# A change to a kernel

A Trainium2 kernel in Tile for eight cores. Each change is traced through the code before it is run; then its result is given, and at the end why.

## The inputs

From the reference program:

~~~python
kernel_name = 'mk_adaln_d1_jaxref_r4_b2df3d'
~~~

The reference program's inputs, by name, type and shape, before any split over the cores:

~~~text
L0_attn_x: bfloat16 [2, 2048, 256]
L0_attn_Wq: bfloat16 [256, 256]
L0_attn_bq: bfloat16 [256]
L0_attn_Aq: bfloat16 [8, 256]
L0_attn_Bq: bfloat16 [256, 8]
L0_attn_Wk: bfloat16 [256, 256]
L0_attn_bk: bfloat16 [256]
L0_attn_Ak: bfloat16 [8, 256]
L0_attn_Bk: bfloat16 [256, 8]
L0_attn_Wv: bfloat16 [256, 256]
L0_attn_bv: bfloat16 [256]
L0_attn_Av: bfloat16 [8, 256]
L0_attn_Bv: bfloat16 [256, 8]
L0_attn_Wo: bfloat16 [256, 256]
L0_attn_bo: bfloat16 [256]
L0_attn_Ao: bfloat16 [8, 256]
L0_attn_Bo: bfloat16 [256, 8]
L0_ffn_gate_w: bfloat16 [8, 256]
L0_ffn_shared_gate: bfloat16 [512, 256]
L0_ffn_shared_up: bfloat16 [512, 256]
L0_ffn_shared_down: bfloat16 [256, 512]
L0_ffn_r_gate: bfloat16 [8, 512, 256]
L0_ffn_r_up: bfloat16 [8, 512, 256]
L0_ffn_r_down: bfloat16 [8, 256, 512]
L0_c: bfloat16 [2, 256]
L0_wmod: bfloat16 [256, 1536]
~~~

## The kernel

This version passes the check below.

~~~python
import numpy as np
import concourse.bass as bass
import concourse.tile as tile
from concourse import mybir
dt = mybir.dt
AF = mybir.ActivationFunctionType
OP = mybir.AluOpType
F32, F16, BF, I32 = dt.float32, dt.float16, dt.bfloat16, dt.int32
KAPPA = 3.6
EPS = 1e-5
SQRT_MAGIC = 532487669.0
NQ = 128
NB = 3
def input_shard_spec():
    return {"L0_attn_x": ("core_a", None, None), "L0_c": ("core_a", None)}
def _constants():
    c = np.zeros((128, 4 * 128 + 2), np.float32)
    c[:, 0:128] = np.eye(128)
    for r in range(4):
        a = 32 * r
        c[a : a + 16, 128 + a + 16] = 1.0
        c[a : a + 16, 256 + a : 256 + a + 16] = KAPPA * KAPPA
        c[a + 16, 384 + a : 384 + a + 32] = 1.0
        c[a + 16, 512] = 1.0
        c[a + 16, 513] = -1.0
    return c.astype(mybir.dt.np(BF))
def kernel(tc: tile.TileContext, ins: dict, outs: list) -> None:
    nc = tc.nc
    P = "L0_attn_"
    x_d = ins[P + "x"]
    out_d = outs[0]
    PS = bass.MemoryType.PSUM
    with (
        nc.allow_low_precision(reason="16-bit operands of matmuls"),
        tc.tile_pool(name="sb", bufs=1) as sb,
        tc.tile_pool(name="pp", bufs=4) as pp,
        tc.tile_pool(name="psS", bufs=2, space=PS) as psS,
        tc.tile_pool(name="psA", bufs=1, space=PS) as psA,
        tc.tile_pool(name="psM", bufs=1, space=PS) as psM,
    ):
        pro_cm = tc.tile_pool(name="pro", bufs=1)
        pro = pro_cm.__enter__()
        pid = nc.sync.partition_id()
        X = [pro.tile([128, 4, 256], BF, name=f"X{j}") for j in range(4)]
        for j in range(4):
            src = x_d[0, bass.ds(((pid + j) % 4) * 512, 512), :]
            nc.sync.dma_start(X[j][:], src.rearrange("(t p) d -> p t d", p=128))
        cc_ = pro.tile([128, 2], BF, name="cc_")
        nc.scalar.dma_start(cc_[:], ins["L0_c"][0, :].rearrange("(t p) -> p t", p=128))
        W = {n: pro.tile([128, 2, 256], BF, name="W" + n) for n in "kqvo"}
        def load_w(eng, n):
            eng.dma_start(W[n][:], ins[P + "W" + n][:, :].rearrange("(t p) c -> p t c", p=128))
        wmod = pro.tile([128, 2, 1536], BF, name="wmod")
        wm_src = ins["L0_wmod"][:, :].rearrange("(t p) c -> p t c", p=128)
        load_w(nc.scalar, "k")
        load_w(nc.scalar, "q")
        nc.scalar.dma_start(wmod[:, :, 0:512], wm_src[:, :, 0:512])
        nc.scalar.preload_act_table_set("exp_and_others")
        load_w(nc.sync, "v")
        nc.sync.dma_start(wmod[:, :, 512:1536], wm_src[:, :, 512:1536])
        load_w(nc.sync, "o")
        tab = sb.tile([128, 514], BF, name="tab")
        nc.gpsimd.dma_start(tab[:], nc.inline_tensor(_constants(), name="cst_tab")[:])
        idb, s1, kmask = tab[:, 0:128], tab[:, 128:256], tab[:, 256:384]
        A, B = {}, {}
        for n in "kqvo":
            A[n] = pro.tile([8, 256], BF, name="A" + n)
            B[n] = pro.tile([128, 2, 8], BF, name="B" + n)
        def load_ab(n):
            nc.gpsimd.dma_start(B[n][:], ins[P + "B" + n][:, :].rearrange("(t p) c -> p t c", p=128))
            nc.gpsimd.dma_start(A[n][:], ins[P + "A" + n][:, :])
        def row(n):
            t = pro.tile([1, 16, 32], BF, name="row" + n)
            nc.vector.memset(t[:], 0.0)
            nc.gpsimd.dma_start(t[:, :, 0:16], ins[P + n][:].rearrange("(o h d) -> o h d", o=1, d=16))
            return t[:].rearrange("o h d -> o (h d)")
        load_ab("k")
        load_ab("q")
        bq_row = row("bq")
        load_ab("v")
        load_ab("o")
        bv_row = row("bv")
        bo_bc = pro.tile([128, 256], BF, name="bo_bc")
        nc.gpsimd.dma_start(bo_bc[:], ins[P + "bo"][:].partition_broadcast(128))
        gwn = pro.tile([8, 256], BF, name="gwn")
        nc.gpsimd.dma_start(gwn[:], ins["L0_ffn_gate_w"][:, :])
        wgT = sb.tile([128, 2, 4608], BF, name="wgT")
        wuT = sb.tile([128, 2, 4608], BF, name="wuT")
        wdT = sb.tile([128, 4, 2304], BF, name="wdT")
        for dst, rn, sn in ((wgT, "r_gate", "shared_gate"), (wuT, "r_up", "shared_up")):
            nc.sync.dma_start_transpose(dst[:, :, 4096:4608], ins["L0_ffn_" + sn][:, :])
            nc.sync.dma_start_transpose(dst[:, :, 0:4096], ins["L0_ffn_" + rn][:, :, :].rearrange("e f h -> (e f) h"))
        nc.sync.dma_start_transpose(wdT[:, :, 2048:2304], ins["L0_ffn_shared_down"][:, :])
        nc.sync.dma_start_transpose(wdT[:, :, 0:2048], ins["L0_ffn_r_down"][:, :, :].rearrange("e h f -> (e h) f"))
        wkT = pro.tile([128, 2, 16, 32], F16, name="wkT")
        wqT = pro.tile([128, 2, 16, 32], F16, name="wqT")
        wks = pro.tile([128, 2, 16, 32], F16, name="wks")
        for t in (wkT, wqT, wks):
            nc.vector.memset(t[:], 0.0)
        ones = sb.tile([128, 128], BF, name="ones")
        nc.vector.memset(ones[:], 1.0)
        V = [sb.tile([128, 4, 16, 32], BF, name=f"V{j}") for j in range(4)]
        for j in range(4):
            nc.gpsimd.memset(V[j][:, :, :, 16:32], 0.0)
            nc.gpsimd.memset(V[j][:, :, :, 16:17], 1.0)
        mhalf = sb.tile([128, 4], F32, name="mhalf")
        nc.gpsimd.memset(mhalf[:], -0.5)
        id16 = sb.tile([128, 128], F16, name="id16")
        nc.vector.tensor_copy(id16[:], idb)
        sgn = sb.tile([128, 2], F32, name="sgn")
        nc.vector.tensor_copy(sgn[:], tab[:, 512:514])
        kone, qneg = sgn[:, 0:1], sgn[:, 1:2]
        selF = sb.tile([128, 128], F32, name="selF")
        th = pro.tile([128, 2], F32, name="th")
        nc.scalar.activation(th[:], cc_[:], AF.Tanh, scale=0.5)
        sc2 = pro.tile([128, 2], F16, name="sc2")
        nc.vector.scalar_tensor_tensor(out=sc2[:], in0=th[:], scalar=1.0, in1=cc_[:], op0=OP.add, op1=OP.mult)
        T2 = psS.tile([128, NB, 512], F32, name="T2", tag="S")
        def mod_cols(mp, ms):
            for k, m in enumerate(ms):
                for h in range(2):
                    for t in range(2):
                        nc.tensor.matmul(
                            mp[:, 2 * k + h : 2 * k + h + 1],
                            wmod[:, t, 256 * m + 128 * h : 256 * m + 128 * h + 128],
                            sc2[:, t : t + 1],
                            start=(t == 0),
                            stop=(t == 1),
                            skip_group_check=True,
                        )
        mod_cols(T2[:, 1, :], (0, 1))
        sa = sb.tile([128, 2], F32, name="sa")
        ca1 = sb.tile([128, 2], F32, name="ca1")
        ca2 = sb.tile([128, 2], F32, name="ca2")
        nc.vector.tensor_scalar(out=sa[:], in0=T2[:, 1, 0:2], scalar1=0.5, scalar2=None, op0=OP.mult)
        nc.vector.tensor_scalar(out=ca1[:], in0=T2[:, 1, 2:4], scalar1=0.5, scalar2=1.0, op0=OP.mult, op1=OP.add)
        nc.vector.tensor_mul(ca2[:], ca1[:], ca1[:])
        def lora_bt(n, bp):
            for t in range(2):
                nc.tensor.matmul(bp[:, 128 * t : 128 * t + 128], B[n][:, t, :], idb, start=True, stop=True, skip_group_check=True)
            bt = pro.tile([8, 256], BF, name="bt" + n)
            nc.vector.tensor_scalar(out=bt[:], in0=bp, scalar1=2.0, scalar2=None, op0=OP.mult)
            return bt
        def wT(n, bt, o):
            for cc in range(2):
                for ot in range(2):
                    oo = o[:, cc, 128 * ot : 128 * ot + 128]
                    nc.tensor.matmul(oo, W[n][:, ot, 128 * cc : 128 * cc + 128], idb, start=True, stop=False, skip_group_check=True)
                    nc.tensor.matmul(oo, A[n][:, 128 * cc : 128 * cc + 128], bt[:, 128 * ot : 128 * ot + 128], start=False, stop=True, skip_group_check=True)
        T1 = psS.tile([128, NB, 512], F32, name="T1", tag="S")
        btk = lora_bt("k", T1[0:8, 0, 0:256])
        btq = lora_bt("q", T1[0:8, 0, 256:512])
        wpk = T1[:, 1, :].rearrange("p (c o) -> p c o", c=2)
        wpq = T1[:, 2, :].rearrange("p (c o) -> p c o", c=2)
        wT("k", btk, wpk)
        wT("q", btq, wpq)
        nc.vector.tensor_copy(wkT[:, :, :, 0:16], wpk.rearrange("p c (h d) -> p c h d", d=16))
        for cc in range(2):
            nc.scalar.activation(
                wks[:, cc, :, 0:16], wpk[:, cc, :].rearrange("p (h d) -> p h d", d=16), AF.Copy, scale=ca2[:, cc : cc + 1]
            )
        nc.vector.tensor_copy(wqT[:, :, :, 0:16], wpq.rearrange("p c (h d) -> p c h d", d=16))
        gm = pro.tile([128, 4, 128], F16, name="gm")
        gp = T2[:, 0, :].rearrange("p (g m) -> p g m", g=4)
        for g in range(4):
            for cc in range(2):
                nc.tensor.matmul(
                    gp[:, g, :],
                    wkT[:, cc, 4 * g : 4 * g + 4, :].rearrange("p h d -> p (h d)"),
                    wks[:, cc, 4 * g : 4 * g + 4, :].rearrange("p h d -> p (h d)"),
                    start=(cc == 0),
                    stop=(cc == 1),
                    skip_group_check=True,
                )
        nc.vector.tensor_mul(gm[:], gp, kmask.rearrange("p (o m) -> p o m", o=1).to_broadcast([128, 4, 128]))
        st = pro.tile([128, 16, 6], F32, name="st")
        mv = pro.tile([128, 16, 2], F32, name="mv")
        rs = pro.tile([128, 16], F32, name="rs")
        nm = pro.tile([128, 16], F32, name="nm")
        z = pro.tile([128, 16, 256], F16, name="z")
        hT = [pro.tile([128, 2, 512], F16, name=f"hT{j}") for j in range(4)]
        def stats(t):
            nc.vector.bn_stats(st[:, t, :], X[t // 4][:, t % 4, :])
            nc.vector.bn_aggr(mv[:, t, :], st[:, t, :])
        def rstd(t0, t1):
            nc.gpsimd.tensor_scalar(out=rs[:, t0:t1], in0=mv[:, t0:t1, 1], scalar1=EPS, scalar2=None, op0=OP.add)
            nc.gpsimd.tensor_tensor(out=rs[:, t0:t1], in0=rs[:, t0:t1], in1=mhalf[:, 0 : t1 - t0], op=OP.pow)
            nc.gpsimd.tensor_scalar(out=nm[:, t0:t1], in0=mv[:, t0:t1, 0], scalar1=-1.0, scalar2=None, op0=OP.mult)
            nc.gpsimd.tensor_mul(nm[:, t0:t1], nm[:, t0:t1], rs[:, t0:t1])
        def norm(t, eng):
            xt = X[t // 4][:, t % 4, :]
            if eng == "act":
                nc.scalar.activation(z[:, t, :], xt, AF.Identity, scale=rs[:, t : t + 1], bias=nm[:, t : t + 1])
            else:
                nc.gpsimd.tensor_scalar(
                    out=z[:, t, :], in0=xt, scalar1=rs[:, t : t + 1], scalar2=nm[:, t : t + 1], op0=OP.mult, op1=OP.add
                )
        def flip(t, tp):
            for cc in range(2):
                nc.tensor.transpose(tp[:, cc, 128 * (t % 4) : 128 * (t % 4) + 128], z[:, t, 128 * cc : 128 * cc + 128], id16[:])
        def modulate(j, tp, a, b, act):
            for cc in range(2):
                if act:
                    nc.scalar.activation(hT[j][:, cc, a:b], tp[:, cc, a:b], AF.Identity, scale=ca1[:, cc : cc + 1], bias=sa[:, cc : cc + 1])
                else:
                    nc.vector.tensor_scalar(
                        out=hT[j][:, cc, a:b], in0=tp[:, cc, a:b], scalar1=ca1[:, cc : cc + 1], scalar2=sa[:, cc : cc + 1], op0=OP.mult, op1=OP.add
                    )
        kT = [[sb.tile([128, 512], F16, name=f"kT{g}_{j}") for j in range(4)] for g in range(4)]
        qT = [sb.tile([128, 4, NQ], F16, name=f"qT{c}") for c in range(4)]
        def hw(w, cc, g):
            return w[:, cc, 4 * g : 4 * g + 4, :].rearrange("p h d -> p (h d)")
        def proj_q(c):
            qp = psM.tile([128, 4, NQ], F32, name="qp", tag="m")
            for g in range(4):
                for cc in range(2):
                    nc.tensor.matmul(qp[:, g, :], hw(wqT, cc, g), hT[0][:, cc, NQ * c : NQ * c + NQ], start=(cc == 0), stop=False, skip_group_check=True)
                nc.tensor.matmul(qp[:, g, :], bq_row[:, 128 * g : 128 * g + 128], ones[0:1, 0:NQ], start=False, stop=True, skip_group_check=True)
            qq = pro.tile([128, 4, NQ], F16, name="qq", bufs=2)
            nc.vector.tensor_scalar(out=qq[:], in0=qp[:], scalar1=0.25, scalar2=None, op0=OP.mult)
            yield
            gq = psM.tile([128, 4, NQ], F32, name="gq", tag="m")
            for g in range(4):
                nc.tensor.matmul(gq[:, g, :], gm[:, g, :], qq[:, g, :], start=True, stop=True, skip_group_check=True)
            tq = pro.tile([128, 4, NQ], BF, name="tq", bufs=2)
            nc.vector.tensor_mul(tq[:], gq[:], qq[:])
            yield
            uq = psM.tile([128, 4, NQ], F32, name="uq", tag="m")
            nc.tensor.matmul(uq[:], s1, tq[:], start=True, stop=True)
            mm = pro.tile([128, 4, NQ], F32, name="mm", bufs=2)
            nc.vector.tensor_scalar(
                out=mm[:].bitcast(I32), in0=uq[:].bitcast(I32), scalar1=0.5, scalar2=SQRT_MAGIC, op0=OP.mult, op1=OP.add
            )
            nc.vector.scalar_tensor_tensor(out=qT[c][:], in0=mm[:], scalar=qneg, in1=qq[:], op0=OP.mult, op1=OP.add)
            yield
        def k_mm(o, g, j):
            for cc in range(2):
                nc.tensor.matmul(o, hw(wkT, cc, g), hT[j][:, cc, :], start=(cc == 0), stop=(cc == 1), skip_group_check=True)
        def k_out(o, g, j, act):
            if act:
                nc.scalar.activation(kT[g][j][:], o, AF.Identity, bias=kone)
            else:
                nc.vector.tensor_scalar(out=kT[g][j][:], in0=o, scalar1=kone, scalar2=None, op0=OP.add)
        def v_mm(o, t):
            for cc in range(2):
                nc.tensor.matmul(o, hT[t // 4][:, cc, 128 * (t % 4) : 128 * (t % 4) + 128], wvT[:, cc, :], start=(cc == 0), stop=(cc == 1), skip_group_check=True)
        def v_out(o, t, act):
            dst = V[t // 4][:, t % 4 : t % 4 + 2, :, 0:16]
            src = o.rearrange("p (t h d) -> p t h d", t=2, d=16)
            if act:
                nc.scalar.copy(dst, src)
            else:
                nc.vector.tensor_copy(dst, src)
        tp0 = psA.tile([128, 2, 512], F16, name="tp0", tag="av", padded_shape=[128, 2, 512])
        stats(0)
        rstd(0, 1)
        norm(0, "act")
        flip(0, tp0)
        modulate(0, tp0, 0, 128, False)
        for t in range(1, 4):
            stats(t)
        rstd(1, 4)
        for t in range(1, 4):
            norm(t, "act" if t != 2 else "pool")
            flip(t, tp0)
        modulate(0, tp0, 128, 512, True)
        T3 = psS.tile([128, NB, 512], F32, name="T3", tag="S")
        for g in range(3):
            k_mm(T3[:, g, :], g, 0)
        k_out(T3[:, 0, :], 0, 0, True)
        k_out(T3[:, 1, :], 1, 0, True)
        k_out(T3[:, 2, :], 2, 0, True)
        for _ in proj_q(0):
            pass
        T4 = psS.tile([128, NB, 512], F32, name="T4", tag="S")
        k_mm(T4[:, 0, :], 3, 0)
        k_out(T4[:, 0, :], 3, 0, False)
        wvT = pro.tile([128, 2, 256], F16, name="wvT")
        btv = lora_bt("v", T4[0:8, 1, 0:256])
        wpv = T4[:, 2, :].rearrange("p (c o) -> p c o", c=2)
        wT("v", btv, wpv)
        nc.vector.tensor_copy(wvT[:], wpv)
        nc.gpsimd.tensor_copy(selF[:], tab[:, 384:512])
        def v_pair(t):
            vp = psM.tile([128, 512], F32, name="vp", tag="m")
            v_mm(vp[:, 0:256], t)
            v_mm(vp[:, 256:512], t + 1)
            v_out(vp[:], t, False)
        v_pair(0)
        v_pair(2)
        done = {0}
        def block(j):
            for t in range(4 * j, 4 * j + 4):
                stats(t)
            rstd(4 * j, 4 * j + 4)
            for t in range(4 * j, 4 * j + 4):
                norm(t, "pool")
            yield
            tp = psM.tile([128, 2, 512], F16, name="tp", tag="m", padded_shape=[128, 2, 512])
            for t in range(4 * j, 4 * j + 4):
                flip(t, tp)
            modulate(j, tp, 0, 512, False)
            yield
            for g in range(4):
                kp = psM.tile([128, 512], F32, name="kp", tag="m")
                k_mm(kp[:], g, j)
                k_out(kp[:], g, j, False)
                yield
            for t in (4 * j, 4 * j + 2):
                v_pair(t)
                yield
            done.add(j)
        ga_bc = sb.tile([128, 256], F32, name="ga_bc")
        gb_bc = sb.tile([128, 256], F32, name="gb_bc")
        woT = sb.tile([128, 4, 256], F16, name="woT")
        xr = sb.tile([128, 4, 256], F32, name="xr")
        gwT = sb.tile([128, 2, 8], BF, name="gwT")
        sbm = sb.tile([128, 2], F32, name="sbm")
        cb1 = sb.tile([128, 2], F32, name="cb1")
        iota = sb.tile([128, 8], F32, name="iota")
        for e in range(8):
            nc.gpsimd.memset(iota[:, e : e + 1], float(e))
        def gate_bc(dst, m, half):
            g_ = psM.tile([128, 256], F32, name="g_", tag="m")
            for t in range(2):
                nc.tensor.matmul(
                    g_[:], sc2[:, t : t + 1].to_broadcast([128, 128]), wmod[:, t, 256 * m : 256 * m + 256], start=(t == 0), stop=(t == 1)
                )
            gv = pro.tile([128, 256], F32, name="gv", bufs=2)
            nc.vector.tensor_scalar(out=gv[:], in0=g_[:], scalar1=0.5, scalar2=None, op0=OP.mult)
            sg = pro.tile([128, 256], F32, name="sg", bufs=2)
            one = 0.5 if half else 1.0
            nc.gpsimd.tensor_scalar(out=sg[:], in0=gv[:], scalar1=0.0, scalar2=2.0 * one, op0=OP.is_ge, op1=OP.mult)
            ng = pro.tile([128, 256], F32, name="ng", bufs=2)
            nc.vector.tensor_scalar(out=ng[:], in0=gv[:], scalar1=-1.0, scalar2=0.25, op0=OP.mult, op1=OP.max)
            nc.vector.tensor_tensor(out=ng[:], in0=gv[:], in1=ng[:], op=OP.max)
            nc.vector.scalar_tensor_tensor(out=dst[:], in0=sg[:], scalar=-one, in1=ng[:], op0=OP.add, op1=OP.mult)
        def late():
            mp2 = psM.tile([128, 512], F32, name="mp2", tag="m")
            mod_cols(mp2[:, 0:4], (3, 4))
            nc.vector.tensor_scalar(out=sbm[:], in0=mp2[:, 0:2], scalar1=0.5, scalar2=None, op0=OP.mult)
            nc.vector.tensor_scalar(out=cb1[:], in0=mp2[:, 2:4], scalar1=0.5, scalar2=1.0, op0=OP.mult, op1=OP.add)
            yield
            gate_bc(ga_bc, 2, False)
            yield
            gate_bc(gb_bc, 5, True)
            yield
            Wop = pro.tile([128, 2, 16, 32], BF, name="Wop")
            nc.gpsimd.memset(Wop[:], 0.0)
            nc.gpsimd.tensor_copy(Wop[:, :, :, 0:16], W["o"][:].rearrange("p t (h d) -> p t h d", d=16))
            Aop = pro.tile([8, 16, 32], BF, name="Aop")
            nc.gpsimd.memset(Aop[:], 0.0)
            nc.gpsimd.tensor_copy(Aop[:, :, 0:16], A["o"][:].rearrange("p (h d) -> p h d", d=16))
            bpo = psM.tile([8, 256], F32, name="bpo", tag="m")
            bto = lora_bt("o", bpo[:])
            yield
            for g0 in (0, 2):
                op_ = psM.tile([128, 2, 256], F32, name="op_", tag="m")
                for g in (g0, g0 + 1):
                    for ot in range(2):
                        o = op_[:, g - g0, 128 * ot : 128 * ot + 128]
                        nc.tensor.matmul(o, Wop[:, ot, 4 * g : 4 * g + 4, :].rearrange("p h d -> p (h d)"), idb, start=True, stop=False, skip_group_check=True)
                        nc.tensor.matmul(
                            o, Aop[:, 4 * g : 4 * g + 4, :].rearrange("p h d -> p (h d)"), bto[:, 128 * ot : 128 * ot + 128],
                            start=False, stop=True, skip_group_check=True,
                        )
                nc.vector.tensor_mul(woT[:, g0 : g0 + 2, :], op_[:], ga_bc[:].rearrange("p (o c) -> p o c", o=1).to_broadcast([128, 2, 256]))
                yield
            bvp = psM.tile([128, 4], F32, name="bvp", tag="m")
            for g in range(4):
                nc.tensor.matmul(bvp[:, g : g + 1], bv_row[:, 128 * g : 128 * g + 128], ones[0:1, 0:1], start=True, stop=True, skip_group_check=True)
            bvc = pro.tile([128, 4], F16, name="bvc")
            nc.vector.tensor_copy(bvc[:], bvp[:])
            yield
            bop = psM.tile([128, 256], F32, name="bop", tag="m")
            for g in range(4):
                nc.tensor.matmul(bop[:], bvc[:, g : g + 1].to_broadcast([128, 128]), woT[:, g, :], start=(g == 0), stop=(g == 3))
            gbo = pro.tile([128, 256], F32, name="gbo")
            nc.vector.tensor_mul(gbo[:], ga_bc[:], bo_bc[:])
            nc.vector.tensor_add(gbo[:], gbo[:], bop[:])
            for t in range(4):
                nc.gpsimd.tensor_add(xr[:, t, :], X[0][:, t, :], gbo[:])
            yield
            for cc in range(2):
                gwp = psM.tile([128, 8], BF, name="gwp", tag="m")
                nc.tensor.transpose(gwp[:], gwn[:, 128 * cc : 128 * cc + 128], idb[0:8, 0:8])
                nc.vector.tensor_copy(gwT[:, cc, :], gwp[:])
            yield
        bg = [block(1), block(2), block(3), proj_q(1), late(), proj_q(2), proj_q(3)]
        def step(k=1):
            for _ in range(k):
                while bg:
                    try:
                        next(bg[0])
                        break
                    except StopIteration:
                        bg.pop(0)
        def mps(shape, dtype, name, wide):
            if wide:
                esz = 2 if dtype in (F16, BF) else 4
                pool, tag = mps.rot[mps.i % 2]
                mps.i += 1
                pad = [shape[0], 2048 * (NB if tag == "S" else 1) // esz]
            else:
                pool, tag, pad = psM, "m", None
            return pool, tag, pad
        def post(c, On, wk, wide):
            nq = NQ
            def ptile(shape, dtype, name):
                if wide:
                    n = int(np.prod(shape[1:]))
                    esz = 2 if dtype in (F16, BF) else 4
                    t = psS.tile([128, NB * 2048 // esz], dtype, name=name, tag="S")
                    ap = t[0 : shape[0], 0:n]
                    if len(shape) == 3:
                        ap = ap.rearrange("p (a b) -> p a b", a=shape[1])
                    return ap
                return psM.tile(shape, dtype, name=name, tag="m")[:]
            ap = ptile([128, 256], F32, "ap")
            for g in range(4):
                nc.tensor.matmul(ap, On[g][:], woT[:, g, :], start=(g == 0), stop=(g == 3))
            x1 = wk.tile([128, 256], F32, name="x1")
            nc.vector.tensor_add(x1[:], ap, xr[:, c, :])
            yield
            s2 = wk.tile([128, 6], F32, name="s2")
            m2 = wk.tile([128, 2], F32, name="m2")
            r2 = wk.tile([128, 1], F32, name="r2")
            nc.vector.bn_stats(s2[:], x1[:])
            nc.vector.bn_aggr(m2[:], s2[:])
            nc.gpsimd.tensor_scalar(out=r2[:], in0=m2[:, 1:2], scalar1=EPS, scalar2=None, op0=OP.add)
            nc.gpsimd.tensor_tensor(out=r2[:], in0=r2[:], in1=mhalf[:, 0:1], op=OP.pow)
            z2 = wk.tile([128, 256], F16, name="z2")
            nc.vector.tensor_scalar(out=z2[:], in0=x1[:], scalar1=m2[:, 0:1], scalar2=r2[:, 0:1], op0=OP.subtract, op1=OP.mult)
            yield
            tp2 = ptile([128, 2, 128], F16, "tp2")
            h2T = wk.tile([128, 2, nq], F16, name="h2T")
            for cc in range(2):
                nc.tensor.transpose(tp2[:, cc, :], z2[:, 128 * cc : 128 * cc + 128], id16[:])
            for cc in range(2):
                nc.vector.tensor_scalar(
                    out=h2T[:, cc, :], in0=tp2[:, cc, :], scalar1=cb1[:, cc : cc + 1], scalar2=sbm[:, cc : cc + 1], op0=OP.mult, op1=OP.add
                )
            yield
            lp = ptile([128, 8], F32, "lp")
            for cc in range(2):
                nc.tensor.matmul(lp, h2T[:, cc, :], gwT[:, cc, :], start=(cc == 0), stop=(cc == 1))
            lg = wk.tile([128, 8], F32, name="lg")
            nc.vector.tensor_copy(lg[:], lp)
            m8 = wk.tile([128, 8], F32, name="m8")
            nc.vector.max(m8[:], lg[:])
            i8 = wk.tile([128, 8], dt.uint32, name="i8")
            nc.vector.max_index(i8[:], m8[:], lg[:])
            i1 = wk.tile([128, 1], F32, name="i1")
            nc.vector.tensor_copy(i1[:], i8[:, 0:1])
            w9 = wk.tile([128, 9], F16, name="w9")
            nc.vector.tensor_scalar(out=w9[:, 0:8], in0=iota[:], scalar1=i1[:, 0:1], scalar2=None, op0=OP.is_equal)
            sg1 = wk.tile([128, 1], F32, name="sg1")
            nc.scalar.activation(sg1[:], m8[:, 0:1], AF.Tanh, scale=0.5)
            nc.vector.tensor_scalar(out=w9[:, 8:9], in0=sg1[:], scalar1=0.5, scalar2=0.5, op0=OP.mult, op1=OP.add)
            yield
            Ar = wk.tile([128, 4, nq], BF, name="Ar")
            As = wk.tile([128, 4, nq], BF, name="As")
            def silu(gu, Ad, f0):
                t_ = wk.tile([128, 2, nq], F32, name="t_")
                nc.scalar.activation(t_[:], gu[:, 0:2, :], AF.Tanh, scale=0.5)
                gs = wk.tile([128, 2, nq], F32, name="gs")
                nc.vector.scalar_tensor_tensor(out=gs[:], in0=t_[:], scalar=1.0, in1=gu[:, 0:2, :], op0=OP.add, op1=OP.mult)
                nc.vector.tensor_mul(Ad[:, f0 : f0 + 2, :], gs[:], gu[:, 2:4, :])
            for f0 in (0, 2):
                gu = ptile([128, 4, nq], F32, "gu")
                for k, wt in ((0, wgT), (1, wuT)):
                    for ft in (f0, f0 + 1):
                        for cc in range(2):
                            nc.tensor.matmul(
                                gu[:, 2 * k + ft - f0, :], wt[:, cc, 4096 + 128 * ft : 4096 + 128 * ft + 128], h2T[:, cc, :],
                                start=(cc == 0), stop=(cc == 1), skip_group_check=True,
                            )
                silu(gu, As, f0)
                yield
            M = wk.tile([128, 9, nq], F16, name="M")
            order = [8] + list(range(8))
            for e0 in range(0, 9, 4):
                es = order[e0 : e0 + 4]
                bp_ = ptile([128, 4, nq], F32, "bp_")
                for k, e in enumerate(es):
                    nc.tensor.matmul(bp_[:, k, :], w9[:, e : e + 1].to_broadcast([128, 128]), id16[:], start=True, stop=True, skip_group_check=True)
                if e0 == 0:
                    nc.vector.tensor_copy(M[:, 8, :], bp_[:, 0, :])
                    nc.vector.tensor_copy(M[:, 0:3, :], bp_[:, 1:4, :])
                else:
                    nc.vector.tensor_copy(M[:, es[0] : es[-1] + 1, :], bp_[:, 0 : len(es), :])
                yield
            xs = wk.tile([128, 2, nq], F16, name="xs")
            nc.vector.tensor_mul(xs[:], h2T[:], M[:, 8:9, :].to_broadcast([128, 2, nq]))
            xe = wk.tile([128, 8, 2, nq], F16, name="xe")
            for e in range(8):
                nc.vector.tensor_mul(xe[:, e], xs[:], M[:, e : e + 1, :].to_broadcast([128, 2, nq]))
                if e % 4 == 3:
                    yield
            for f0 in (0, 2):
                gu = ptile([128, 4, nq], F32, "gu")
                for k, wt in ((0, wgT), (1, wuT)):
                    for ft in (f0, f0 + 1):
                        for e in range(8):
                            for cc in range(2):
                                nc.tensor.matmul(
                                    gu[:, 2 * k + ft - f0, :], wt[:, cc, 512 * e + 128 * ft : 512 * e + 128 * ft + 128], xe[:, e, cc, :],
                                    start=(e == 0 and cc == 0), stop=(e == 7 and cc == 1), skip_group_check=True,
                                )
                            if e % 4 == 3:
                                yield
                silu(gu, Ar, f0)
                yield
            Ae = wk.tile([128, 8, 4, nq], BF, name="Ae")
            for e in range(8):
                nc.vector.tensor_mul(Ae[:, e], Ar[:], M[:, e : e + 1, :].to_broadcast([128, 4, nq]))
                if e % 2:
                    yield
            yp = ptile([128, 256], F32, "yp")
            for ft in range(4):
                nc.tensor.matmul(yp, As[:, ft, :], wdT[:, ft, 2048:2304], start=(ft == 0), stop=False, skip_group_check=True)
            for e in range(8):
                for ft in range(4):
                    nc.tensor.matmul(yp, Ae[:, e, ft, :], wdT[:, ft, 256 * e : 256 * e + 256], start=False, stop=(e == 7 and ft == 3), skip_group_check=True)
                yield
            t1 = wk.tile([128, 256], F32, name="t1")
            nc.vector.tensor_mul(t1[:], yp, gb_bc[:])
            mine = wk.tile([128, 256], BF, name="mine")
            nc.vector.tensor_add(mine[:], t1[:], x1[:])
            gather(c, mine, wk)
            yield
        ov = out_d[:, :, :].rearrange("b (i k p) d -> p (b i) k d", i=4, k=4, p=128)
        def gather(c, mine, wk):
            every = wk.tile([128, 8, 256], BF, name="every")
            with tc.collective(replica_groups=[list(range(8))], shared_outs=[every[:]], sems=1) as cc:
                (recv,) = cc.sems
                cc.remote_dma_broadcast_einops(every[:], mine[:], remote_sem=recv, repeat="R p f -> S p R f")
                cc.wait_inc(recv, 16, acquire=[every[:]])
            for h in range(2):
                eng = nc.sync if h == 0 else nc.scalar
                if c < 3:
                    eng = nc.sync
                eng.dma_start(ov[:, 4 * h : 4 * h + 4, c, :], every[:, 4 * h : 4 * h + 4, :])
        pend = []
        def attend(c, units, wk, av, On, steps):
            def finish(g):
                osb = wk.tile([128, NQ], F32, name="osb", bufs=4)
                nc.vector.tensor_copy(osb[:], av[:, g, :])
                yield
                dp = psM.tile([128, NQ], F32, name="dp", tag="m")
                nc.tensor.matmul(dp[:], selF[:], osb[:], start=True, stop=True)
                rec = wk.tile([128, NQ], F32, name="rec")
                nc.vector.reciprocal(rec[:], dp[:])
                on = wk.tile([128, NQ], F16, name="on", bufs=8)
                nc.vector.tensor_mul(on[:], osb[:], rec[:])
                On[g] = on
                yield
            seen = {}
            def flush(Pt, us):
                for n, (g, j, r) in enumerate(us):
                    for kk in range(4):
                        first = r not in seen if c == 0 else (j == 0 and kk == 0)
                        seen[r] = 1
                        nc.tensor.matmul(
                            av[32 * r : 32 * r + 32, g, :],
                            V[j][:, kk, 4 * g + r, :],
                            Pt[:, n, kk * NQ : (kk + 1) * NQ],
                            start=first,
                            stop=(j == 3 and kk == 3),
                            tile_position=(0, 32 * r),
                            skip_group_check=True,
                        )
                    if j == 3 and r == 3:
                        f = finish(g)
                        next(f)
                        bg.insert(0, f)
            for i in range(0, len(units), NB):
                us = units[i : i + NB]
                for (g, j, r) in us:
                    while j not in done:
                        step(1)
                S = psS.tile([128, NB, 512], F32, name="S", tag="S")
                for kk in range(4):
                    for n, (g, j, r) in enumerate(us):
                        nc.tensor.matmul(
                            S[:, n, kk * NQ : (kk + 1) * NQ],
                            kT[g][j][32 * r : 32 * r + 17, kk * 128 : (kk + 1) * 128],
                            qT[c][32 * r : 32 * r + 17, g, :],
                            start=True,
                            stop=True,
                            tile_position=(32 * r, 0),
                            skip_group_check=True,
                        )
                Pt = pp.tile([128, NB, 512], BF, name="Pt")
                nc.scalar.activation(Pt[:, 0 : len(us), :], S[:, 0 : len(us), :], AF.Exp)
                pend.append((flush, Pt, us))
                if len(pend) > 1:
                    f, a, b = pend.pop(0)
                    f(a, b)
                step(steps)
        by_block = [(g, j, r) for j in range(4) for g in range(4) for r in range(4)]
        by_group = [(g, j, r) for g in range(4) for j in range(4) for r in range(4)]
        wk_cm = wk = None
        for c in range(4):
            av = psA.tile([128, 4, NQ], F32, name="av", tag="av")
            On = {}
            if c == 0:
                w0_cm = tc.tile_pool(name="w0", bufs=2)
                w0 = w0_cm.__enter__()
                attend(0, by_block, w0, av, On, 2)
            else:
                attend(c, by_group, wk, av, On, 2)
            while pend:
                f, a, b = pend.pop(0)
                f(a, b)
            if c == 0:
                step(10000)
                on0 = {}
                for g in range(4):
                    on0[g] = sb.tile([128, NQ], F16, name=f"on0_{g}")
                    nc.gpsimd.tensor_copy(on0[g][:], On[g][:])
                On = on0
                w0_cm.__exit__(None, None, None)
                pro_cm.__exit__(None, None, None)
                wk_cm = tc.tile_pool(name="wk", bufs=2, reuse_waits="tile")
                wk = wk_cm.__enter__()
            bg.append(post(c, On, wk, c == 3))
        step(10000)
        wk_cm.__exit__(None, None, None)
~~~

## The check

Each version is built for the chip and then run in the instruction-level simulator with its race detector on. The run must end, and the outputs must be finite and agree with the reference within bounds. A version can fail by a data race, a semaphore race, a deadlock, NaN or inf, wrong values, a read of memory that it has not written, or a refusal by the build. The simulator fills memory that was never written with NaN and refuses most reads of bytes that still belong to an earlier tile. Tile gives a tile its slot at its first write; tiles of one tag take their slots in the order in which the code first writes them, while other ready work may be reordered; a deadlock over slots is found when the kernel is built.

## Change 1, to the kernel above

~~~diff
--- before.py
+++ after.py
@@ -30,8 +30,10 @@
     x_d = ins[P + "x"]
     out_d = outs[0]
     PS = bass.MemoryType.PSUM
+    ET = mybir.EngineType
     with (
         nc.allow_low_precision(reason="16-bit operands of matmuls"),
+        tc.manual_schedule(),
         tc.tile_pool(name="sb", bufs=1) as sb,
         tc.tile_pool(name="pp", bufs=4) as pp,
         tc.tile_pool(name="psS", bufs=2, space=PS) as psS,
@@ -42,48 +44,59 @@
         pro = pro_cm.__enter__()
         pid = nc.sync.partition_id()
         X = [pro.tile([128, 4, 256], BF, name=f"X{j}") for j in range(4)]
-        for j in range(4):
+        W = {n: pro.tile([128, 2, 256], BF, name="W" + n) for n in "kqvo"}
+        A = {n: pro.tile([8, 256], BF, name="A" + n) for n in "kqvo"}
+        B = {n: pro.tile([128, 2, 8], BF, name="B" + n) for n in "kqvo"}
+        def load_x(j):
             src = x_d[0, bass.ds(((pid + j) % 4) * 512, 512), :]
             nc.sync.dma_start(X[j][:], src.rearrange("(t p) d -> p t d", p=128))
+        def load_w(eng, n):
+            eng.dma_start(W[n][:], ins[P + "W" + n][:, :].rearrange("(t p) c -> p t c", p=128))
+        def load_a(eng, n):
+            eng.dma_start(A[n][:], ins[P + "A" + n][:, :])
+        def load_b(eng, n):
+            eng.dma_start(B[n][:], ins[P + "B" + n][:, :].rearrange("(t p) c -> p t c", p=128))
+        wmod = pro.tile([128, 2, 1536], BF, name="wmod")
+        wm_src = ins["L0_wmod"][:, :].rearrange("(t p) c -> p t c", p=128)
+        rows = {}
+        for n in ("bq", "bv"):
+            rows[n] = pro.tile([1, 16, 32], BF, name="row" + n)
+            nc.vector.memset(rows[n][:], 0.0)
+        def load_row(n):
+            nc.gpsimd.dma_start(rows[n][:, :, 0:16], ins[P + n][:].rearrange("(o h d) -> o h d", o=1, d=16))
+        tab = sb.tile([128, 514], BF, name="tab")
+        nc.gpsimd.dma_start(tab[:], nc.inline_tensor(_constants(), name="cst_tab")[:])
+        idb, s1, kmask = tab[:, 0:128], tab[:, 128:256], tab[:, 256:384]
+        load_x(0)
+        load_w(nc.scalar, "k")
         cc_ = pro.tile([128, 2], BF, name="cc_")
         nc.scalar.dma_start(cc_[:], ins["L0_c"][0, :].rearrange("(t p) -> p t", p=128))
-        W = {n: pro.tile([128, 2, 256], BF, name="W" + n) for n in "kqvo"}
-        def load_w(eng, n):
-            eng.dma_start(W[n][:], ins[P + "W" + n][:, :].rearrange("(t p) c -> p t c", p=128))
-        wmod = pro.tile([128, 2, 1536], BF, name="wmod")
-        wm_src = ins["L0_wmod"][:, :].rearrange("(t p) c -> p t c", p=128)
-        load_w(nc.scalar, "k")
+        load_b(nc.sync, "k")
+        load_b(nc.sync, "q")
+        load_a(nc.gpsimd, "k")
+        load_a(nc.gpsimd, "q")
         load_w(nc.scalar, "q")
         nc.scalar.dma_start(wmod[:, :, 0:512], wm_src[:, :, 0:512])
         nc.scalar.preload_act_table_set("exp_and_others")
+        load_x(1)
         load_w(nc.sync, "v")
+        load_row("bq")
+        load_b(nc.gpsimd, "v")
+        load_a(nc.gpsimd, "v")
+        load_x(2)
+        load_x(3)
         nc.sync.dma_start(wmod[:, :, 512:1536], wm_src[:, :, 512:1536])
         load_w(nc.sync, "o")
-        tab = sb.tile([128, 514], BF, name="tab")
-        nc.gpsimd.dma_start(tab[:], nc.inline_tensor(_constants(), name="cst_tab")[:])
-        idb, s1, kmask = tab[:, 0:128], tab[:, 128:256], tab[:, 256:384]
-        A, B = {}, {}
-        for n in "kqvo":
-            A[n] = pro.tile([8, 256], BF, name="A" + n)
-            B[n] = pro.tile([128, 2, 8], BF, name="B" + n)
-        def load_ab(n):
-            nc.gpsimd.dma_start(B[n][:], ins[P + "B" + n][:, :].rearrange("(t p) c -> p t c", p=128))
-            nc.gpsimd.dma_start(A[n][:], ins[P + "A" + n][:, :])
-        def row(n):
-            t = pro.tile([1, 16, 32], BF, name="row" + n)
-            nc.vector.memset(t[:], 0.0)
-            nc.gpsimd.dma_start(t[:, :, 0:16], ins[P + n][:].rearrange("(o h d) -> o h d", o=1, d=16))
-            return t[:].rearrange("o h d -> o (h d)")
-        load_ab("k")
-        load_ab("q")
-        bq_row = row("bq")
-        load_ab("v")
-        load_ab("o")
-        bv_row = row("bv")
+        bq_row = rows["bq"][:].rearrange("o h d -> o (h d)")
+        bv_row = rows["bv"][:].rearrange("o h d -> o (h d)")
         bo_bc = pro.tile([128, 256], BF, name="bo_bc")
-        nc.gpsimd.dma_start(bo_bc[:], ins[P + "bo"][:].partition_broadcast(128))
         gwn = pro.tile([8, 256], BF, name="gwn")
-        nc.gpsimd.dma_start(gwn[:], ins["L0_ffn_gate_w"][:, :])
+        def load_rest():
+            load_b(nc.gpsimd, "o")
+            load_a(nc.gpsimd, "o")
+            load_row("bv")
+            nc.gpsimd.dma_start(bo_bc[:], ins[P + "bo"][:].partition_broadcast(128))
+            nc.gpsimd.dma_start(gwn[:], ins["L0_ffn_gate_w"][:, :])
         wgT = sb.tile([128, 2, 4608], BF, name="wgT")
         wuT = sb.tile([128, 2, 4608], BF, name="wuT")
         wdT = sb.tile([128, 4, 2304], BF, name="wdT")
@@ -100,9 +113,10 @@
         ones = sb.tile([128, 128], BF, name="ones")
         nc.vector.memset(ones[:], 1.0)
         V = [sb.tile([128, 4, 16, 32], BF, name=f"V{j}") for j in range(4)]
-        for j in range(4):
-            nc.gpsimd.memset(V[j][:, :, :, 16:32], 0.0)
-            nc.gpsimd.memset(V[j][:, :, :, 16:17], 1.0)
+        def v_pad(j, eng):
+            eng.memset(V[j][:, :, :, 16:32], 0.0)
+            eng.memset(V[j][:, :, :, 16:17], 1.0)
+        v_pad(0, nc.gpsimd)
         mhalf = sb.tile([128, 4], F32, name="mhalf")
         nc.gpsimd.memset(mhalf[:], -0.5)
         id16 = sb.tile([128, 128], F16, name="id16")
@@ -112,10 +126,10 @@
         kone, qneg = sgn[:, 0:1], sgn[:, 1:2]
         selF = sb.tile([128, 128], F32, name="selF")
         th = pro.tile([128, 2], F32, name="th")
-        nc.scalar.activation(th[:], cc_[:], AF.Tanh, scale=0.5)
         sc2 = pro.tile([128, 2], F16, name="sc2")
-        nc.vector.scalar_tensor_tensor(out=sc2[:], in0=th[:], scalar=1.0, in1=cc_[:], op0=OP.add, op1=OP.mult)
-        T2 = psS.tile([128, NB, 512], F32, name="T2", tag="S")
+        sa = sb.tile([128, 2], F32, name="sa")
+        ca1 = sb.tile([128, 2], F32, name="ca1")
+        ca2 = sb.tile([128, 2], F32, name="ca2")
         def mod_cols(mp, ms):
             for k, m in enumerate(ms):
                 for h in range(2):
@@ -128,13 +142,6 @@
                             stop=(t == 1),
                             skip_group_check=True,
                         )
-        mod_cols(T2[:, 1, :], (0, 1))
-        sa = sb.tile([128, 2], F32, name="sa")
-        ca1 = sb.tile([128, 2], F32, name="ca1")
-        ca2 = sb.tile([128, 2], F32, name="ca2")
-        nc.vector.tensor_scalar(out=sa[:], in0=T2[:, 1, 0:2], scalar1=0.5, scalar2=None, op0=OP.mult)
-        nc.vector.tensor_scalar(out=ca1[:], in0=T2[:, 1, 2:4], scalar1=0.5, scalar2=1.0, op0=OP.mult, op1=OP.add)
-        nc.vector.tensor_mul(ca2[:], ca1[:], ca1[:])
         def lora_bt(n, bp):
             for t in range(2):
                 nc.tensor.matmul(bp[:, 128 * t : 128 * t + 128], B[n][:, t, :], idb, start=True, stop=True, skip_group_check=True)
@@ -147,32 +154,7 @@
                     oo = o[:, cc, 128 * ot : 128 * ot + 128]
                     nc.tensor.matmul(oo, W[n][:, ot, 128 * cc : 128 * cc + 128], idb, start=True, stop=False, skip_group_check=True)
                     nc.tensor.matmul(oo, A[n][:, 128 * cc : 128 * cc + 128], bt[:, 128 * ot : 128 * ot + 128], start=False, stop=True, skip_group_check=True)
-        T1 = psS.tile([128, NB, 512], F32, name="T1", tag="S")
-        btk = lora_bt("k", T1[0:8, 0, 0:256])
-        btq = lora_bt("q", T1[0:8, 0, 256:512])
-        wpk = T1[:, 1, :].rearrange("p (c o) -> p c o", c=2)
-        wpq = T1[:, 2, :].rearrange("p (c o) -> p c o", c=2)
-        wT("k", btk, wpk)
-        wT("q", btq, wpq)
-        nc.vector.tensor_copy(wkT[:, :, :, 0:16], wpk.rearrange("p c (h d) -> p c h d", d=16))
-        for cc in range(2):
-            nc.scalar.activation(
-                wks[:, cc, :, 0:16], wpk[:, cc, :].rearrange("p (h d) -> p h d", d=16), AF.Copy, scale=ca2[:, cc : cc + 1]
-            )
-        nc.vector.tensor_copy(wqT[:, :, :, 0:16], wpq.rearrange("p c (h d) -> p c h d", d=16))
         gm = pro.tile([128, 4, 128], F16, name="gm")
-        gp = T2[:, 0, :].rearrange("p (g m) -> p g m", g=4)
-        for g in range(4):
-            for cc in range(2):
-                nc.tensor.matmul(
-                    gp[:, g, :],
-                    wkT[:, cc, 4 * g : 4 * g + 4, :].rearrange("p h d -> p (h d)"),
-                    wks[:, cc, 4 * g : 4 * g + 4, :].rearrange("p h d -> p (h d)"),
-                    start=(cc == 0),
-                    stop=(cc == 1),
-                    skip_group_check=True,
-                )
-        nc.vector.tensor_mul(gm[:], gp, kmask.rearrange("p (o m) -> p o m", o=1).to_broadcast([128, 4, 128]))
         st = pro.tile([128, 16, 6], F32, name="st")
         mv = pro.tile([128, 16, 2], F32, name="mv")
         rs = pro.tile([128, 16], F32, name="rs")
@@ -251,41 +233,74 @@
                 nc.scalar.copy(dst, src)
             else:
                 nc.vector.tensor_copy(dst, src)
+        T1 = psS.tile([128, NB, 512], F32, name="T1", tag="S")
+        T2 = psS.tile([128, NB, 512], F32, name="T2", tag="S")
         tp0 = psA.tile([128, 2, 512], F16, name="tp0", tag="av", padded_shape=[128, 2, 512])
+        nc.scalar.activation(th[:], cc_[:], AF.Tanh, scale=0.5)
+        nc.vector.scalar_tensor_tensor(out=sc2[:], in0=th[:], scalar=1.0, in1=cc_[:], op0=OP.add, op1=OP.mult)
         stats(0)
-        rstd(0, 1)
+        btk = lora_bt("k", T1[0:8, 0, 0:256])
+        stats(1)
+        rstd(0, 2)
+        wpk = T1[:, 1, :].rearrange("p (c o) -> p c o", c=2)
+        wpq = T1[:, 2, :].rearrange("p (c o) -> p c o", c=2)
+        wT("k", btk, wpk)
+        mod_cols(T2[:, 1, :], (0, 1))
         norm(0, "act")
+        nc.vector.tensor_copy(wkT[:, :, :, 0:16], wpk.rearrange("p c (h d) -> p c h d", d=16))
+        nc.vector.tensor_scalar(out=ca1[:], in0=T2[:, 1, 2:4], scalar1=0.5, scalar2=1.0, op0=OP.mult, op1=OP.add)
+        nc.vector.tensor_scalar(out=sa[:], in0=T2[:, 1, 0:2], scalar1=0.5, scalar2=None, op0=OP.mult)
+        nc.vector.tensor_mul(ca2[:], ca1[:], ca1[:])
+        stats(2)
+        btq = lora_bt("q", T2[0:8, 2, 0:256])
+        wT("q", btq, wpq)
         flip(0, tp0)
+        nc.vector.tensor_copy(wqT[:, :, :, 0:16], wpq.rearrange("p c (h d) -> p c h d", d=16))
+        stats(3)
+        rstd(2, 4)
+        for cc in range(2):
+            nc.scalar.activation(
+                wks[:, cc, :, 0:16], wpk[:, cc, :].rearrange("p (h d) -> p h d", d=16), AF.Copy, scale=ca2[:, cc : cc + 1]
+            )
         modulate(0, tp0, 0, 128, False)
+        gp = T2[:, 0, :].rearrange("p (g m) -> p g m", g=4)
+        for g in range(4):
+            for cc in range(2):
+                nc.tensor.matmul(gp[:, g, :], hw(wkT, cc, g), hw(wks, cc, g), start=(cc == 0), stop=(cc == 1), skip_group_check=True)
+        q0 = proj_q(0)
+        norm(1, "act")
+        norm(2, "act")
+        norm(3, "act")
+        next(q0)
+        nc.vector.tensor_mul(gm[:], gp, kmask.rearrange("p (o m) -> p o m", o=1).to_broadcast([128, 4, 128]))
         for t in range(1, 4):
-            stats(t)
-        rstd(1, 4)
-        for t in range(1, 4):
-            norm(t, "act" if t != 2 else "pool")
             flip(t, tp0)
         modulate(0, tp0, 128, 512, True)
+        next(q0)
         T3 = psS.tile([128, NB, 512], F32, name="T3", tag="S")
         for g in range(3):
             k_mm(T3[:, g, :], g, 0)
         k_out(T3[:, 0, :], 0, 0, True)
         k_out(T3[:, 1, :], 1, 0, True)
-        k_out(T3[:, 2, :], 2, 0, True)
-        for _ in proj_q(0):
-            pass
-        T4 = psS.tile([128, NB, 512], F32, name="T4", tag="S")
-        k_mm(T4[:, 0, :], 3, 0)
-        k_out(T4[:, 0, :], 3, 0, False)
+        next(q0)
         wvT = pro.tile([128, 2, 256], F16, name="wvT")
-        btv = lora_bt("v", T4[0:8, 1, 0:256])
-        wpv = T4[:, 2, :].rearrange("p (c o) -> p c o", c=2)
-        wT("v", btv, wpv)
-        nc.vector.tensor_copy(wvT[:], wpv)
-        nc.gpsimd.tensor_copy(selF[:], tab[:, 384:512])
+        def wv_prep():
+            T4 = psS.tile([128, NB, 512], F32, name="T4", tag="S")
+            k_mm(T4[:, 0, :], 3, 0)
+            btv = lora_bt("v", T4[0:8, 1, 0:256])
+            wpv = T4[:, 2, :].rearrange("p (c o) -> p c o", c=2)
+            wT("v", btv, wpv)
+            k_out(T3[:, 2, :], 2, 0, False)
+            k_out(T4[:, 0, :], 3, 0, False)
+            nc.vector.tensor_copy(wvT[:], wpv)
+            v_pad(1, nc.gpsimd)
+            nc.gpsimd.tensor_copy(selF[:], tab[:, 384:512])
         def v_pair(t):
             vp = psM.tile([128, 512], F32, name="vp", tag="m")
             v_mm(vp[:, 0:256], t)
             v_mm(vp[:, 256:512], t + 1)
             v_out(vp[:], t, False)
+        wv_prep()
         v_pair(0)
         v_pair(2)
         done = {0}
@@ -295,6 +310,10 @@
             rstd(4 * j, 4 * j + 4)
             for t in range(4 * j, 4 * j + 4):
                 norm(t, "pool")
+            if j == 1:
+                load_rest()
+            if j < 3:
+                v_pad(j + 1, nc.gpsimd)
             yield
             tp = psM.tile([128, 2, 512], F16, name="tp", tag="m", padded_shape=[128, 2, 512])
             for t in range(4 * j, 4 * j + 4):
@@ -318,8 +337,6 @@
         sbm = sb.tile([128, 2], F32, name="sbm")
         cb1 = sb.tile([128, 2], F32, name="cb1")
         iota = sb.tile([128, 8], F32, name="iota")
-        for e in range(8):
-            nc.gpsimd.memset(iota[:, e : e + 1], float(e))
         def gate_bc(dst, m, half):
             g_ = psM.tile([128, 256], F32, name="g_", tag="m")
             for t in range(2):
@@ -336,6 +353,8 @@
             nc.vector.tensor_tensor(out=ng[:], in0=gv[:], in1=ng[:], op=OP.max)
             nc.vector.scalar_tensor_tensor(out=dst[:], in0=sg[:], scalar=-one, in1=ng[:], op0=OP.add, op1=OP.mult)
         def late():
+            for e in range(8):
+                nc.gpsimd.memset(iota[:, e : e + 1], float(e))
             mp2 = psM.tile([128, 512], F32, name="mp2", tag="m")
             mod_cols(mp2[:, 0:4], (3, 4))
             nc.vector.tensor_scalar(out=sbm[:], in0=mp2[:, 0:2], scalar1=0.5, scalar2=None, op0=OP.mult)
@@ -387,23 +406,25 @@
                 nc.vector.tensor_copy(gwT[:, cc, :], gwp[:])
             yield
         bg = [block(1), block(2), block(3), proj_q(1), late(), proj_q(2), proj_q(3)]
+        fins = []
+        held = [False]
         def step(k=1):
             for _ in range(k):
-                while bg:
+                queue = fins if fins and not held[0] else bg
+                while queue:
                     try:
-                        next(bg[0])
+                        tok = next(queue[0])
+                        if queue is bg:
+                            held[0] = tok == "held"
                         break
                     except StopIteration:
-                        bg.pop(0)
-        def mps(shape, dtype, name, wide):
-            if wide:
-                esz = 2 if dtype in (F16, BF) else 4
-                pool, tag = mps.rot[mps.i % 2]
-                mps.i += 1
-                pad = [shape[0], 2048 * (NB if tag == "S" else 1) // esz]
-            else:
-                pool, tag, pad = psM, "m", None
-            return pool, tag, pad
+                        queue.pop(0)
+                        held[0] = False
+                        if fins:
+                            queue = fins
+        def drain():
+            while fins or bg:
+                step()
         def post(c, On, wk, wide):
             nq = NQ
             def ptile(shape, dtype, name):
@@ -508,7 +529,7 @@
                                     start=(e == 0 and cc == 0), stop=(e == 7 and cc == 1), skip_group_check=True,
                                 )
                             if e % 4 == 3:
-                                yield
+                                yield "held"
                 silu(gu, Ar, f0)
                 yield
             Ae = wk.tile([128, 8, 4, nq], BF, name="Ae")
@@ -522,7 +543,7 @@
             for e in range(8):
                 for ft in range(4):
                     nc.tensor.matmul(yp, Ae[:, e, ft, :], wdT[:, ft, 256 * e : 256 * e + 256], start=False, stop=(e == 7 and ft == 3), skip_group_check=True)
-                yield
+                yield "held"
             t1 = wk.tile([128, 256], F32, name="t1")
             nc.vector.tensor_mul(t1[:], yp, gb_bc[:])
             mine = wk.tile([128, 256], BF, name="mine")
@@ -573,7 +594,7 @@
                     if j == 3 and r == 3:
                         f = finish(g)
                         next(f)
-                        bg.insert(0, f)
+                        fins.append(f)
             for i in range(0, len(units), NB):
                 us = units[i : i + NB]
                 for (g, j, r) in us:
@@ -614,7 +635,7 @@
                 f, a, b = pend.pop(0)
                 f(a, b)
             if c == 0:
-                step(10000)
+                drain()
                 on0 = {}
                 for g in range(4):
                     on0[g] = sb.tile([128, NQ], F16, name=f"on0_{g}")
@@ -625,5 +646,5 @@
                 wk_cm = tc.tile_pool(name="wk", bufs=2, reuse_waits="tile")
                 wk = wk_cm.__enter__()
             bg.append(post(c, On, wk, c == 3))
-        step(10000)
+        drain()
         wk_cm.__exit__(None, None, None)
~~~

### Trace

1. The hunks, in order.
 a. `ET = mybir.EngineType` and `tc.manual_schedule()` are added.
 b. The loads are reordered: helpers `load_x`, `load_a`, `load_b`, `load_row`; dicts W, A, B and rows; `load_rest` deferred.
 c. `v_pad(j, eng)` replaces the V memset loop.
 d. `sc2`, `sa`, `ca1`, `ca2` and the T1/T2 work move below the helpers.
 e. The prologue is interleaved by hand over T1, T2, tp0, T3, T4 (tag "S" with 2 slots of 3 banks, tag "av" with 1 slot) and q0 (tag "m", 1 slot); btq moves to T2 bank 2.
 f. `wv_prep` wraps the T4 work. `block` gains `load_rest` and `v_pad`, and the iota memsets enter `late`.
 g. `fins`, `held`, a new `step` and `drain` appear; `mps` goes; some yields become `"held"`.
 h. `fins.append(f)` replaces `bg.insert(0, f)`.

2. What does `tc.manual_schedule()` do? Its body is not printed and the Trainium skill does not say. The name and the hand interleaving indicate that program order becomes issue order. The hazard to test is then a slot wait whose release comes later in program order. `ET` is never used and is harmless if the name exists.

3. Names and first writes among the loads. `load_x(0)` is issued before `stats(0)`. B and A of k and q, W k and W q are loaded before `lora_bt` and `wT`; v is loaded before `wv_prep`. `wmod[:, :, 0:512]` holds columns 256·0 to 256·1+255, exactly what `mod_cols(..., (0, 1))` reads. Columns 512 to 1535 feed m = 2 to 5 in `late`; that DMA is also in the prologue. `rows[n]` is memset whole before `load_row` fills 0:16. `bq_row` is only a view, and "bq" is loaded before `next(q0)`. Nothing here reads early.

4. Deferred loads: `load_rest()` writes B["o"], A["o"], rows["bv"][0:16], `bo_bc` and `gwn`. Who reads them? Only `late`, fifth in `bg`. `load_rest` runs in the first segment of `block(1)`, which is bg[0]. So each write precedes its read. The iota memsets run in the first segment of `late`, and `post(0)` is appended only after the c = 0 `drain()`.

5. V padding. V[0] comes from `v_pad(0)`, V[1] from `wv_prep`, V[2] from `block(1)` (j+1 = 2), V[3] from `block(2)` (j+1 = 3); `block(3)` pads nothing because of `j < 3`. All four are covered. `flush` reads V[3] only for units with j = 3, and `while j not in done: step(1)` holds those until `block(3)` has ended, so `block(2)` has too. Closed.

6. Slots of tag "S". First writes: T1 by `lora_bt("k")`, T2 by `mod_cols`, T3 by `k_mm(T3[:, g, :])`, T4 inside `wv_prep`, then S. T3 takes T1's slot. T1's last readers are the `bt` scaling (bank 0), the wkT copy and wks activations (bank 1) and the wqT copy (bank 2), all placed before T3. T4 takes T2's slot: `gp` is read by the gm multiply, bank 1 by ca1/sa, bank 2 by btq, all before `wv_prep`. The first S needs T3. Its last read, `k_out(T3[:, 2, :], 2, 0, False)`, follows T4's first write, but T4 does not need T3, so no cycle forms. The second S needs T4, last read by the wvT copy before `attend`.

7. Prologue values. `rstd(0, 2)` follows stats 0 and 1; `rstd(2, 4)` follows stats 2 and 3, each using two mhalf columns. `norm(0)` precedes `flip(0)`, and `modulate(0, tp0, 0, 128)` follows ca1 and sa. `next(q0)` reads hT[0][0:128], just written, and wqT. The second `next` needs gm, multiplied before it. The third writes qT[0]. q0 is never resumed again, but its third yield is the last statement.
 Is ca2 ready for wks? `nc.vector.tensor_mul(ca2[:], ca1[:], ca1[:])` stands earlier.
 kT[0..1][0] are written before `wv_prep`, kT[2..3][0] inside it.

8. Written bits. In T2 bank 1 each column opens with t = 0 and adds at t = 1 before the next column opens. The Trainium skill's PSUM page says a first matmul clears bits over its bank and quadrants, and here no other group is open then. btq in bank 2 is single-shot. `gp` in bank 0 closes each g before the next. wpq stays in T1 bank 2 and each quarter closes before the next opens. tp0 is only transposed into, with no sums. Cross-engine use of one bank is ordered by the framework's dependencies.

9. The single slot of tag "m". Can `dp` be first written while another "m" tile still has accesses to come? In `block`, `proj_q` and `late` every "m" tile is written and read within one segment. In `post`, ap, tp2, lp, the first gu and bp_ also close before their yields. Two do not: the second gu, with `yield "held"` after e = 3 and e = 7, and yp, with `yield "held"` per e. There `queue = fins if fins and not held[0] else bg` selects bg, so dp is not traced. After the final held yield the next segment runs `silu` or `t1` and yields None, clearing `held`. So dp enters only after the last read.

10. Does `post(c)` start with On complete? Post yields: 1+1+1+1 (x1, z2, h2T, w9), 2 (shared gu), 3 (bp_), 2 (xe), 18 (gu), 4 (Ae), 8 (yp), 1 = 42. An attend has 22 trips (64 units by 3) and 44 steps; each fin costs two. In attend 1, three fins take 6, leaving 38 for `post(0)`, which stands in yp with `held` true. Group 3's fin is appended by the end flush, then `post(1)` is appended. In attend 2 `post(0)` runs on and ends by StopIteration: `held[0] = False; if fins: queue = fins`. The fin therefore runs before `post(1)` builds ap. If `held` clears earlier, the next step picks fins. On[3] is present either way.

11. Buffer counts. `on` has 8 slots: c = 3's first `on` reuses c = 1's, whose ap matmuls were issued when `post(1)` began in attend 2. `osb` has 4 slots: c = 2, g = 0 reuses c = 1, g = 0, consumed long before; the g = 3 fin waits only about five steps. For c = 0 the four finishes fall at the end, four osb tiles in four slots, with no held post. `rec` is written and read in one segment. Different posts do not interleave, so wk tiles with 2 slots release in order. av's next first write follows the four osb copies issued by `next(f)`.

12. `drain`: `while fins or bg: step()`. With fins non-empty and not held, each step advances a fin or pops it; with only bg it advances bg[0]. A held flag with bg empty cannot arise, since popping clears it. Four fins finish before on0 copies On[g], and before w0 and pro close. For c = 3 the fin of group 3 likewise precedes `post(3)`, whose wide tiles use tag "S" after the last S was read.

13. Cross-core part. `gather` is unchanged; every core traces the same send, then wait. `every` has two slots, and slot 0's output DMAs are issued two posts earlier. How manual scheduling places the ready signals is not printed. The transposes stay on sync only, in the prologue, so there is one transposing stream; separation from remote sends is the framework's.

14. Weighing. No space grows, the removed `mps` was called only within itself, and no operand moved to an illegal engine (gpsimd touches SBUF only). The riskiest new access is `dp` taking tag "m" beside a half-filled gu or yp, closed by `fins and not held[0]`. What remains uncertain is the unseen `manual_schedule` and its treatment of the collective. The forecast is a pass, with deadlock the likeliest alternative.

Verdict before the run: it passes the check (chance of passing: 80 in 100).

### Result

The version passed the check.

## Why change 1 passed

A near version deadlocked:

~~~text
concourse.bass_interp.DeadlockException: Deadlock detected!
Tile dp_1653 (needed by I-1654, InstMatmult from kernel.py::570) is waiting for a slot of tag 'm' of pool 'psM' (bufs=1); all of that tag's slots are held by gu_1615.
If the tiles on a line above must be live at the same time, raise bufs= for their tag or give some of them another tag.
Core 0, ins I-1656, InstReciprocal from kernel.py::572 deadlocked waiting for instruction I-1654, InstMatmult from kernel.py::570 to complete in instruction I-1656
Core 0, ins I-1658, InstTensorTensor from kernel.py::574 deadlocked waiting for instruction I-1656, InstReciprocal from kernel.py::572 to complete in instruction I-1658
[cut]
~~~

From that version to this one (the hunks that bear on the fault; 2 others are left out):

~~~diff
--- before.py
+++ after.py
@@ -407,21 +407,23 @@
             yield
         bg = [block(1), block(2), block(3), proj_q(1), late(), proj_q(2), proj_q(3)]
+        fins = []
+        held = [False]
         def step(k=1):
             for _ in range(k):
-                while bg:
+                queue = fins if fins and not held[0] else bg
+                while queue:
                     try:
-                        next(bg[0])
+                        tok = next(queue[0])
+                        if queue is bg:
+                            held[0] = tok == "held"
                         break
                     except StopIteration:
-                        bg.pop(0)
-        def mps(shape, dtype, name, wide):
-            if wide:
-                esz = 2 if dtype in (F16, BF) else 4
-                pool, tag = mps.rot[mps.i % 2]
-                mps.i += 1
-                pad = [shape[0], 2048 * (NB if tag == "S" else 1) // esz]
-            else:
-                pool, tag, pad = psM, "m", None
-            return pool, tag, pad
+                        queue.pop(0)
+                        held[0] = False
+                        if fins:
+                            queue = fins
+        def drain():
+            while fins or bg:
+                step()
         def post(c, On, wk, wide):
             nq = NQ
@@ -528,5 +530,5 @@
                                 )
                             if e % 4 == 3:
-                                yield
+                                yield "held"
                 silu(gu, Ar, f0)
                 yield
@@ -542,5 +544,5 @@
                 for ft in range(4):
                     nc.tensor.matmul(yp, Ae[:, e, ft, :], wdT[:, ft, 256 * e : 256 * e + 256], start=False, stop=(e == 7 and ft == 3), skip_group_check=True)
-                yield
+                yield "held"
             t1 = wk.tile([128, 256], F32, name="t1")
             nc.vector.tensor_mul(t1[:], yp, gb_bc[:])
@@ -593,5 +595,5 @@
                         f = finish(g)
                         next(f)
-                        bg.insert(0, f)
+                        fins.append(f)
             for i in range(0, len(units), NB):
                 us = units[i : i + NB]
~~~

The place most easily broken is tag "m" of `psM`: one slot, shared by `dp` in `finish` and by the routed `gu` and `yp`, which `post` leaves half-filled across yields. Together with `fins.append(f)`, three lines keep it right: `yield "held"`, `held[0] = tok == "held"` and `queue = fins if fins and not held[0] else bg`. The osb copy is still traced at once by `next(f)`, but while such a tile is open the `dp` part of a finish is traced only after `silu` or `t1` has read it.

The near version has plain yields and `bg.insert(0, f)`, so the next `step` traces `dp` first. By its code, attend 1 takes 12 steps in trips 0 to 5, and `post(0)` then stands at its 12th yield, after e = 3 of the first routed `gu`. Trip 6 inserts the finish. That matches the printed pair: `dp_1653` waits for the slot "held by gu_1615", and no earlier `dp` meets an open `gu`. The remaining `gu` matmuls and `silu` come later in program order, and with `tc.manual_schedule()` likely stay behind the waiting matmul.

The kernel before the change had the same insert and yields, but no `tc.manual_schedule()`; likely other ready work, the rest of `gu`, could be scheduled past `dp`. The rule, that a waiter for the slot of a one-slot tag must not precede its holder's remaining accesses in an engine's fixed order, comes from the message and the code. A deadlock over slots is found when the kernel is built, so the near version gave no output to compare. The same collision on `yp` is not run.

On a chip. No chip run of this version is shown, and a pass in the simulator leaves that open.

The trace in hindsight. The forecast was right; step 9 decided it. Recounted and correct: 42 yields, 22 trips, 44 steps, 38 left for `post(0)`.

Step 10 is false in "ends by StopIteration ... The fin therefore runs before": the 42nd yield is plain and clears `held`, so the next step picks the fin, and the StopIteration comes after it. The conclusion stands: the fin still runs before `post(1)` builds ap, the step's hedge covers the order, and On[3] is ready either way.

Step 11, "waits only about five steps", is near enough: the fin waits four steps (yields 39 to 42) and runs in the fifth.

Step 14, "called only within itself": `mps` was never called; its body only uses `mps.rot` and `mps.i`. The same step calls `dp` beside a half-filled `gu` or `yp` a "new access"; the kernel before traced it too, and only the schedule is new.

Steps 2 and 13 rest on the unprinted body of `manual_schedule`; the pass settles step 2's doubt over slots at the build, and step 13's for the simulator only.

To carry over. When a change fixes the schedule to program order, look at every generator that yields with a tile of a one-slot tag still unfinished, and check that nothing traced in between first-writes another tile of that tag.
